# A change to a kernel

A Trainium2 kernel in raw Bass for eight cores. Each change is traced through the code before it is run; then its result is given, and at the end why.

## The inputs

From the reference program:

~~~python
kernel_name = 'mk_seq_postln_d1_jaxref_1024_168f1f'
def setup_inputs(seed: int = 0):
    np.random.seed(seed)
    _w = jnp.asarray
    def _L0_attn_setup():
        import jax, jax.numpy as jnp
        import numpy as np
        EMBED_DIM = 1024
        NUM_HEADS = 16
        HEAD_DIM = EMBED_DIM // NUM_HEADS
        def _kernel_exp(x):
            return jnp.exp(x - jnp.max(x, axis=-1, keepdims=True))
        key = jax.random.key(seed)
        ks = jax.random.split(key, 9)
        s = 1.0 / np.sqrt(EMBED_DIM)
        inp = {'x': jax.random.normal(ks[0], (4, 8192, EMBED_DIM), dtype=jnp.float32)}
        for i, name in enumerate(['q', 'k', 'v', 'o']):
            inp[f'W{name}'] = jax.random.uniform(ks[1 + 2 * i], (EMBED_DIM, EMBED_DIM), jnp.float32, -s, s)
            inp[f'b{name}'] = jax.random.uniform(ks[2 + 2 * i], (EMBED_DIM,), jnp.float32, -s, s)
        return inp
    _L0_attn_in = _L0_attn_setup()
    def _L0_ffn_setup():
        import jax, jax.numpy as jnp
        import numpy as np
        EPS = 1e-05
        def _quantize(W):
            gamma = jnp.mean(jnp.abs(W))
            return jnp.clip(jnp.round(W / (gamma + EPS)), -1.0, 1.0)
        key = jax.random.key(seed)
        k_x, k_w1, k_b1, k_w2, k_b2 = jax.random.split(key, 5)
        n_embd = 1024
        d_ff = 4 * n_embd
        B, S = (4, 4096)
        bound1 = 1.0 / np.sqrt(n_embd)
        bound2 = 1.0 / np.sqrt(d_ff)
        x = jax.random.normal(k_x, (B, S, n_embd), dtype=jnp.float32)
        W1 = jax.random.uniform(k_w1, (d_ff, n_embd), jnp.float32, -bound1, bound1)
        b1 = jax.random.uniform(k_b1, (d_ff,), jnp.float32, -bound1, bound1)
        W2 = jax.random.uniform(k_w2, (n_embd, d_ff), jnp.float32, -bound2, bound2)
        b2 = jax.random.uniform(k_b2, (n_embd,), jnp.float32, -bound2, bound2)
        return {'x': x, 'W1': W1, 'b1': b1, 'W2': W2, 'b2': b2}
    _L0_ffn_in = _L0_ffn_setup()
    _d = {
        "L0_attn_x": _L0_attn_in["x"],
        "L0_attn_Wq": _L0_attn_in["Wq"],
        "L0_attn_bq": _L0_attn_in["bq"],
        "L0_attn_Wk": _L0_attn_in["Wk"],
        "L0_attn_bk": _L0_attn_in["bk"],
        "L0_attn_Wv": _L0_attn_in["Wv"],
        "L0_attn_bv": _L0_attn_in["bv"],
        "L0_attn_Wo": _L0_attn_in["Wo"],
        "L0_attn_bo": _L0_attn_in["bo"],
        "L0_ffn_W1": _L0_ffn_in["W1"],
        "L0_ffn_b1": _L0_ffn_in["b1"],
        "L0_ffn_W2": _L0_ffn_in["W2"],
        "L0_ffn_b2": _L0_ffn_in["b2"],
    }
    _x0 = _d["L0_attn_x"]
    _d["L0_attn_x"] = jax.random.normal(jax.random.fold_in(jax.random.key(seed), 1), (16, 2048, 1024), dtype=_x0.dtype)
    del _x0
    return _d
~~~

## The kernel

This version passes the check below. Parts that the changes do not touch are left out, as marked.

~~~python
import numpy as np
import concourse.bass as bass
import concourse.mybir as mybir
from concourse.bass_utils import run_bass_kernel_spmd
# ... lines 5 to 12 stand in the diff
NCORES = 8
NSEQ = 2
S = 2048
D = 1024
H = 16
# ... lines 18 to 24 left out
NJ = 16
NPAIR = NG * NJ
NU = 16
EPS_LN = 1e-5
EPS_Q = 1e-5
EPS_DEN = 1e-6
# ... lines 31 to 39 stand in the diff
AT_WO = AT_M0 + 32768
AT_REST = AT_WO + 32768
SB_END = 212864
# ... lines 43 to 64 left out
    for P in range(NPAIR):
# ... lines 66 to 73 left out
def build_program():
    nc = bass.Bass("TRN2", target_bir_lowering=False)
    xfm = nc.dram_tensor("xfm", [NSEQ, NP, 128, S], F32, kind="ExternalInput").ap()
    xtm = nc.dram_tensor("xtm", [NSEQ, NT, 128, D], F32, kind="ExternalInput").ap()
    wqT = nc.dram_tensor("wqT", [NP, 128, D], F32, kind="ExternalInput").ap()
    wkT = nc.dram_tensor("wkT", [NP, 128, D], F32, kind="ExternalInput").ap()
    wvT = nc.dram_tensor("wvT", [NP, 128, D], F32, kind="ExternalInput").ap()
    woT = nc.dram_tensor("woT", [NP, 128, D], F32, kind="ExternalInput").ap()
    w1r = nc.dram_tensor("w1r", [F4C, 128, NP, 128], F32, kind="ExternalInput").ap()
    w2r = nc.dram_tensor("w2r", [F4C, 128, D], F32, kind="ExternalInput").ap()
    bqd = nc.dram_tensor("bqd", [D], F32, kind="ExternalInput").ap()
    bkd = nc.dram_tensor("bkd", [D], F32, kind="ExternalInput").ap()
    bvd = nc.dram_tensor("bvd", [D], F32, kind="ExternalInput").ap()
    bod = nc.dram_tensor("bod", [D], F32, kind="ExternalInput").ap()
    b1d = nc.dram_tensor("b1d", [128, F4C], F32, kind="ExternalInput").ap()
    b2d = nc.dram_tensor("b2d", [D], F32, kind="ExternalInput").ap()
    out = nc.dram_tensor("out", [NSEQ, NT, 128, D], F32, kind="ExternalOutput").ap()
    w1t = nc.dram_tensor("w1t", [NJ, 128, 7, 512], F8, kind="Internal").ap()
    w2t = nc.dram_tensor("w2t", [7, 128, NJ, 512], F8, kind="Internal").ap()
    x1td = nc.dram_tensor("x1td", [NG, 128, NP, 512], F32, kind="Internal").ap()
# ... lines 94 to 100 stand in the diff
            g = nc.sbuf_tensor(f"pad{at}_{specs[0][0]}", [128, at // 4], F32)
            g.__enter__()
            open_.append(g)
        size = at
        for name, shape, dt in specs:
# ... lines 106 to 108 left out
            size += -(-int(np.prod(shape[1:])) * {F32: 4, BF16: 2, F16: 2, F8: 1}[dt] // 32) * 32
        assert size <= end, (specs[0][0], size, end)
        for g in reversed(open_):
            g.__exit__(None, None, None)
        return got
    def two(m, name):
# ... lines 115 to 123 stand in the diff
              [(f"xgl{i}", [128, NP, 128], BF16) for i in range(4)])
    xg = [m[f"xg{i}"] for i in range(4)]
    xgl = [m[f"xgl{i}"] for i in range(4)]
# ... lines 127 to 133 left out
    m = stack(AT_REST, SB_END, [("wv_h", [128, NP, D], BF16), ("wv_l", [128, NP, D], BF16),
                                ("wrc0", [128, D], F32), ("wrc1", [128, D], F32),
                                ("bk_r", [128, D], F32), ("bv_r", [128, D], F32),
                                ("kkern0", [128, D], F32), ("kkern1", [128, D], F32),
# ... lines 138 to 144 stand in the diff
    m = stack(AT_M0, AT_WO, [("m0_h", [128, NP, D], BF16), ("m0_l", [128, NP, D], BF16)])
    mh, ml = [m["m0_h"], wo_h], [m["m0_l"], wo_l]
    m = stack(AT_REST, SB_END, [("bq_r", [128, D], F32), ("ksrep", [128, D], F32),
# ... lines 148 to 158 left out
                                ("nma0", [128, H], F32), ("nma1", [128, H], F32),
                                ("den0", [128, H], F32), ("den1", [128, H], F32),
# ... lines 161 to 164 left out
    m = stack(AT_WQ, AT_M0, [("xq0", [128, 4, 256], F32), ("xq1", [128, 4, 256], F32),
# ... lines 166 to 173 left out
    boph, bopl, s1p, u2p = [m["boph0"]], [m["bopl0"]], two(m, "s1p"), two(m, "u2p")
    m = stack(AT_M0, AT_REST, [("w1s", [128, NJ, 7, 4, 128], F8),
                               ("u3p0", [128, 256], F32), ("u3p1", [128, 256], F32)])
    w1s, u3p = m["w1s"], two(m, "u3p")
# ... lines 178 to 181 left out
    st11, st12, st21, st22 = (two(m, f"st{q}") for q in (11, 12, 21, 22))
# ... lines 183 to 204 left out
    ra, rb, lA12, lS4 = two(m, "ra"), two(m, "rb"), m["lA12"], m["lS4"]
# ... lines 206 to 209 left out
    lA22, s1u, u2u, u3u = m["lA22"], two(m, "s1u"), two(m, "u2u"), two(m, "u3u")
# ... lines 211 to 219 left out
    PB = [ps(f"p{i}") for i in range(8)]
    p0, p1, p2, p3, p4, p5, p6, p7 = PB
    mbank = (p2, p3, p4, p5)
    def mk(name):
        g = nc.semaphore(name)
        h = g.__enter__()
        held.append(g)
        return h
    def mks(name, n):
        return [mk(f"{name}{i}") for i in range(n)]
    d_bk, d_bv, d_b1, d_bq, d_bo, d_b2 = (mk(f"d_{n}") for n in ("bk", "bv", "b1", "bq", "bo", "b2"))
    d_xg, d_wrc, d_wsl, d_wsp, d_xt = mks("d_xg", 4), mks("d_wrc", 2), mks("d_wsl", 2), mks("d_wsp", 2), mks("d_xt", 2)
    d_gam, d_gamb, d_kso, d_ksr = mk("d_gam"), mk("d_gamb"), mk("d_kso"), mk("d_ksr")
    d_w1t, d_x1t, d_x1b = mk("d_w1t"), mks("d_x1t", 2), mks("d_x1b", 2)
    d_w1, d_xq, d_vsl, d_vst = mks("d_w1", 4), mks("d_xq", 4), mks("d_vsl", 2), mks("d_vst", 2)
    d_h11, d_h12, d_h21, d_h22 = mks("d_h11", 2), mks("d_h12", 2), mks("d_h21", 2), mks("d_h22", 2)
    d_w2, d_a11, d_a21, d_a12 = mks("d_w2", 4), mk("d_a11"), mk("d_a21"), mk("d_a12")
    d_a22, d_ra, d_rb = mks("d_a22", 2), mks("d_ra", 2), mks("d_rb", 2)
    d_oa, d_ob = mks("d_oa", 2), mks("d_ob", 2)
    g_con, g_kvz = mk("g_con"), mk("g_kvz")
    t_k, t_v, t_kv, t_gam, t_kst = mk("t_k"), mk("t_v"), mk("t_kv"), mk("t_gam"), mk("t_kst")
    t_q, t_kvt, t_m, t_qtr, t_o, t_x1 = mk("t_q"), mk("t_kvt"), mk("t_m"), mk("t_qtr"), mk("t_o"), mk("t_x1")
    t_p, t_u = mk("t_p"), mk("t_u")
    s_wkh, s_sph, s_kexp = mk("s_wkh"), mk("s_sph"), mk("s_kexp")
    s_kvt, s_mh, s_qexp, s_qTh, s_x1T, s_ln1 = (mk(f"s_{n}") for n in ("kvt", "mh", "qexp", "qTh", "x1T", "ln1"))
# ... lines 245 to 251 stand in the diff
    v_xtb, v_o, v_ln1, v_x1b = mk("v_xtb"), mk("v_o"), mk("v_ln1"), mk("v_x1b")
    v_db1, v_xt, v_xo, v_v2 = mk("v_db1"), mk("v_xt"), mk("v_xo"), mk("v_v2")
    v_u2, v_u3, v_c22, v_c21, v_c12 = mk("v_u2"), mk("v_u3"), mk("v_c22"), mk("v_c21"), mk("v_c12")
    v_lA11, v_lS2, v_lS3, v_lS1, v_lA22, v_lA12, v_lS4 = (
        mk(f"v_{n}") for n in ("lA11", "lS2", "lS3", "lS1", "lA22", "lA12", "lS4"))
    v_S1, v_S2, v_S3, v_S4 = mk("v_S1"), mk("v_S2"), mk("v_S3"), mk("v_S4")
    v_uu2, v_uu3, v_ln2 = mk("v_uu2"), mk("v_uu3"), mk("v_ln2")
    v_res = mk("v_res")
    v_c = mk("v_c")
# ... lines 261 to 272 left out
    def slab_free(u):
# ... lines 274 to 276 left out
        kind, k = uses[b][n - 1]
# ... lines 278 to 290 left out
    def load_slab(e, kind, k, src):
# ... lines 292 to 295 left out
        e.dma_start(out=wsl[b][:], in_=src).then_inc(slab_full((kind, k))[0], 16)
    def sync_program(e):
# ... lines 298 to 326 left out
        def load_rest(u):
# ... lines 328 to 331 left out
            e.dma_start(out=rb[u % 2][:], in_=x1bd[tb, :, :]).then_inc(d_rb[u % 2], 16)
            e.dma_start(out=ra[u % 2][:], in_=x1bd[ta, :, :]).then_inc(d_ra[u % 2], 16)
        e.dma_start(out=bk_r[:], in_=bkd[None, :].broadcast_to([128, D])).then_inc(d_bk, 16)
        e.dma_start(out=bv_r[:], in_=bvd[None, :].broadcast_to([128, D])).then_inc(d_bv, 16)
        e.dma_start(out=b1_c[:], in_=b1d[:, :]).then_inc(d_b1, 16)
# ... lines 337 to 341 left out
        for t in range(NTT):
            if t + 1 < NTT:
                load_x(e, t + 1)
            if t < NT:
# ... lines 346 to 353 stand in the diff
                for q in (2 * (t - NT), 2 * (t - NT) + 1):
                    load_slab(e, "q", q, slab_src(t - NT + NJ * (q % 2)))
        for n in range(3):
# ... lines 357 to 359 left out
        e.wait_ge(v_qc, 4 * NJ)
# ... lines 361 to 384 left out
        for P in range(NPAIR):
# ... lines 386 to 435 left out
    def tensor_program(e):
# ... lines 437 to 449 left out
        def kv(t):
# ... lines 451 to 455 left out
            for pr in range(8):
                off = (pr % 3) * 129
                last = e.matmul(PB[4 + pr // 3][:, off:off + 129],
# ... lines 459 to 461 left out
                                stop=(i == NT - 1 and (pr % 3 == 2 or pr == 7)))
            last.then_inc(t_kv, 1)
# ... lines 464 to 469 stand in the diff
            e.wait_ge(g_kvz, 16 * (si + 1))
            if si == 0:
# ... lines 472 to 474 left out
            for rr in range(2):
                for k in range(4):
                    pr = 4 * rr + k
                    last = e.transpose((p6, p7)[rr][:, k * 128:(k + 1) * 128],
                                       kvacc[si][:, pr * 129:pr * 129 + 128], ident[:])
# ... lines 480 to 536 left out
        def ffn1(P):
            g, j = divmod(P, NJ)
            banks = PB[4 * (P % 2):4 * (P % 2) + 4]
            for i in range(7):
                bank = banks[B1_BANK[i]]
                if i == 0:
# ... lines 543 to 548 left out
                    else:
                        e.wait_ge(s_h11, P - 1)
                elif i == 1 and P >= 2:
                    e.wait_ge(v_c21, P - 1)
                elif i == 2:
# ... lines 554 to 559 left out
                    else:
                        e.wait_ge(v_u3, P - 1)
                elif i == 3:
                    if P == 2:
                        e.wait_ge(s_x1T, 2 * NTT)
                    elif P >= 3:
                        e.wait_ge(v_c12, P - 1)
                elif i == 4:
                    e.wait_ge(s_s1, P + 1)
                elif i == 5:
                    e.wait_ge(v_u2, P + 1)
                elif i == 6:
                    e.wait_ge(v_c22, P + 1)
# ... lines 573 to 581 left out
        def ffn2(u):
# ... lines 583 to 585 left out
            for i in range(7):
# ... lines 587 to 592 left out
                if i == 0:
                    if u < 2:
                        e.wait_ge(s_h11, NPAIR - 1 + u)
                    else:
                        e.wait_ge(v_c, 4 * (u - 2) + 3)
                elif i == 1:
                    if u < 2:
                        e.wait_ge(v_c21, NPAIR - 1 + u)
                    else:
                        e.wait_ge(v_c, 4 * (u - 2) + 2)
                elif i == 2:
                    if u < 2:
                        e.wait_ge(v_u3, NPAIR - 1 + u)
                    else:
                        e.wait_ge(v_uu3, u - 1)
                elif i == 3:
                    if u < 2:
                        e.wait_ge(v_c12, NPAIR - 1 + u)
# ... lines 611 to 623 left out
        for t in range(NTT):
# ... lines 625 to 631 left out
            if t % NT:
                kv(t - 1)
            if t == NT - 1:
# ... lines 635 to 640 stand in the diff
            if t == NTT - 1:
                kv(t)
        for n in range(NTT + 2):
# ... lines 644 to 664 left out
        for P in range(NPAIR):
            if P == 2:
                e.wait_ge(v_u3, 1)
                e.wait_ge(v_c12, 1)
# ... lines 669 to 672 left out
    def scalar_program(e):
        def split_hi(k):
# ... lines 675 to 677 left out
            e.activation(wh[:, c, :], wsl[b][:], AF.Identity).then_inc(s_sph, 1)
        def kv_hi(si):
# ... lines 680 to 683 left out
            for rr in range(2):
                e.wait_ge(t_kvt, 2 * si + rr + 1)
                e.activation(kvTh[:, 4 * rr:4 * rr + 4, :].rearrange("p a b -> p (a b)"), (p6, p7)[rr][:, :],
                             AF.Identity).then_inc(s_kvt, 1)
        def m_hi(si):
            for k in range(16):
                pr, hf = divmod(k, 2)
                e.wait_ge(t_m, 16 * si + k + 1)
                e.activation(mh[si][:, pr, hf * 512:hf * 512 + 512], mbank[k % 4][:, :], AF.Identity).then_inc(s_mh, 1)
# ... lines 693 to 695 left out
        def q_hi(n):
            for rr in range(2):
# ... lines 698 to 700 left out
                e.activation(qTh[n % 2][:, 4 * rr:4 * rr + 4, :].rearrange("p a b -> p (a b)"), (p4, p5)[rr][:, :],
                             AF.Identity).then_inc(s_qTh, 1)
        def x1_turned(n):
            banks = (p2, p3) if n == NTT - 1 else (p6, p7)
            for rr in range(2):
# ... lines 706 to 708 left out
                e.activation(x1T[n % 2][:, 4 * rr:4 * rr + 4, :].rearrange("p a b -> p (a b)"), banks[rr][:, :],
                             AF.Identity).then_inc(s_x1T, 1)
        def ln1_sum(n):
            b = n % 2
            e.wait_ge(v_o, 2 * n + 2)
            e.activation(junk[:], x1[b][:], AF.Identity, accum_out=lnt[:, b:b + 1]).then_inc(s_ln1, 1)
        def ln1_rest(n):
# ... lines 716 to 722 left out
            e.activation(lnt[:, 8 + b:9 + b], lnt[:, 6 + b:7 + b], AF.Ln, bias=epsc[:, 0:1]).then_inc(s_ln1, 1)
            e.wait_ge(s_ln1, 6 * n + 3)
            e.activation(lnt[:, 10 + b:11 + b], lnt[:, 8 + b:9 + b], AF.Exp, scale=-0.5).then_inc(s_ln1, 1)
            e.wait_ge(s_ln1, 6 * n + 4)
            e.activation(lnt[:, 12 + b:13 + b], lnt[:, 2 + b:3 + b], AF.Identity,
                         scale=lnt[:, 10 + b:11 + b]).then_inc(s_ln1, 1)
            e.wait_ge(s_ln1, 6 * n + 5)
            e.activation(x1[b][:], x1[b][:], AF.Identity, bias=lnt[:, 12 + b:13 + b],
                         scale=lnt[:, 10 + b:11 + b]).then_inc(s_ln1, 1)
        def x_operand_hi(g, i):
# ... lines 733 to 747 left out
            e.activation(boph[g % 2][:, i, :, :], src[:], AF.Identity).then_inc(s_xo, 1)
        def f1_start(P):
            b = P % 2
# ... lines 751 to 757 stand in the diff
            bt, jj = divmod(P, 4)
            e.wait_ge(t_p, 7 * P + 5)
# ... lines 760 to 768 stand in the diff
            e.wait_ge(v_c21, P + 1)
            e.activation(st21[bt % 2][:, :, jj, :], st21[bt % 2][:, :, jj, :], AF.Relu,
                         bias=db1[:, j:j + 1]).then_inc(s_h21, 1)
        def ln2_sums(u):
            b = u % 2
            e.wait_ge(v_c, 4 * u + 2)
            e.activation(junk2[:], rb[b][:], AF.Identity, accum_out=lnt2[:, 1:2]).then_inc(s_ln2, 1)
            e.wait_ge(v_c, 4 * u + 4)
            e.wait_ge(s_ln2, 8 * u + 1)
            e.activation(junk2[:], ra[b][:], AF.Identity, accum_out=lnt2[:, 0:1]).then_inc(s_ln2, 1)
        def ln2_rest(u):
            b = u % 2
            e.wait_ge(v_ln2, 4 * u + 2)
            e.activation(junk2[:], rb[b][:], AF.Square, scale=LN2_SQ, bias=lnt2[:, 5:6],
                         accum_out=lnt2[:, 7:8]).then_inc(s_ln2, 1)
            e.wait_ge(s_ln2, 8 * u + 3)
            e.activation(junk2[:], ra[b][:], AF.Square, scale=LN2_SQ, bias=lnt2[:, 4:5],
# ... lines 786 to 789 left out
            e.activation(lnt2[:, 10:12], lnt2[:, 8:10], AF.Exp, scale=-0.5).then_inc(s_ln2, 1)
            e.wait_ge(v_ln2, 4 * u + 4)
            e.activation(rb[b][:], rb[b][:], AF.Identity, bias=lnt2[:, 13:14], scale=lnt2[:, 11:12]).then_inc(s_ln2, 1)
            e.activation(ra[b][:], ra[b][:], AF.Identity, bias=lnt2[:, 12:13], scale=lnt2[:, 10:11]).then_inc(s_ln2, 1)
        for c in range(NP):
            e.wait_ge(d_wrc[c % 2], 16 * (c // 2 + 1))
            e.activation(wk_h[:, c, :], wrc[c % 2][:], AF.Identity).then_inc(s_wkh, 1)
# ... lines 797 to 827 left out
        for P in range(NPAIR):
# ... lines 829 to 837 left out
        for u in range(NU):
# ... lines 839 to 844 left out
            e.activation(s1u[b][:], PB[4 * b][:, :], AF.Identity).then_inc(s_us1, 1)
# ... lines 846 to 849 left out
    def vector_program(e):
# ... lines 851 to 854 left out
        def x_lo(n):
            e.wait_ge(d_xg[n % 4], 16 * (n // 4 + 1))
            e.tensor_tensor(xgl[n % 4][:], xg[n % 4][:], xgh[n % 4], op=OP.subtract).then_inc(v_xl, 1)
        def split_lo(k):
# ... lines 859 to 861 left out
            e.scalar_tensor_tensor(wl[:, c, :], wsl[b][:], 1.0, wh[:, c, :],
                                   op0=OP.mult, op1=OP.subtract).then_inc(v_spl, 1)
        def gamma_slab(g):
            e.wait_ge(*slab_full(("gam", g)))
            e.tensor_reduce(absps[:, g:g + 1], wsl[g % 2][:], axis=AX.X, op=OP.add,
                            apply_absolute_value=True).then_inc(v_gam, 1)
        def gamma_end():
# ... lines 869 to 883 stand in the diff
                e.wait_ge(*slab_full(("q", q)))
                if q == 0:
                    e.wait_ge(v_thr, 4)
                else:
                    e.wait_ge(v_qt, q)
                e.tensor_scalar(scr0[:], wsl[r][:], thr[:, 1:2], None, op0=OP.is_lt,
                                saturate=False).then_inc(v_qlt, 1)
                e.wait_ge(v_qlt, q + 1)
# ... lines 892 to 895 left out
                e.scalar_tensor_tensor(dst, wsl[r][:].rearrange("p (a b) -> p a b", a=2), thr[:, 0:1],
                                       scr0[:].rearrange("p (a b) -> p a b", a=2),
                                       op0=OP.is_gt, op1=OP.subtract, saturate=False).then_inc(v_qt, 1)
            e.wait_ge(v_qt, 2 * j + 2)
            e.tensor_tensor(qout[:, W1_S1, :], qout[:, W1_A21, :], qout[:, W1_A22, :], op=OP.add,
                            saturate=False).then_inc(v_qc, 1)
            e.tensor_tensor(qout[:, W1_S3, :], qout[:, W1_A11, :], qout[:, W1_A21, :], op=OP.subtract,
                            saturate=False).then_inc(v_qc, 1)
            e.wait_ge(v_qc, 4 * j + 1)
            e.tensor_tensor(qout[:, W1_S2, :], qout[:, W1_S1, :], qout[:, W1_A11, :], op=OP.subtract,
                            saturate=False).then_inc(v_qc, 1)
            e.wait_ge(v_qc, 4 * j + 3)
            e.tensor_tensor(qout[:, W1_S4, :], qout[:, W1_A12, :], qout[:, W1_S2, :], op=OP.subtract,
                            saturate=False).then_inc(v_qc, 1)
        def quant_w2(k):
# ... lines 911 to 919 left out
            elif step in (1, 3):
# ... lines 921 to 924 left out
                e.scalar_tensor_tensor(dst, vsl[r][:].rearrange("p (a b) -> p a b", a=2), thr[:, 2:3],
                                       vscr[:].rearrange("p (a b) -> p a b", a=2),
                                       op0=OP.is_gt, op1=OP.subtract, saturate=False).then_inc(v_v2, 1)
# ... lines 928 to 932 left out
        def boundary(si):
# ... lines 934 to 941 left out
            e.tensor_copy(ksrow[:, :], p7[0:8, 0:128]).then_inc(v_ksr, 1)
        def kv_lo(si):
            for rr in range(2):
                e.wait_ge(s_kvt, 2 * si + rr + 1)
                e.scalar_tensor_tensor(kvTl[:, 4 * rr:4 * rr + 4, :].rearrange("p a b -> p (a b)"),
                                       (p6, p7)[rr][:, :], 1.0,
                                       kvTh[:, 4 * rr:4 * rr + 4, :].rearrange("p a b -> p (a b)"),
                                       op0=OP.mult, op1=OP.subtract).then_inc(v_kvt, 1)
        def m_lo(si):
            for k in range(16):
# ... lines 952 to 954 left out
                e.scalar_tensor_tensor(ml[si][:, pr, cols], mbank[k % 4][:, :], 1.0, mh[si][:, pr, cols],
                                       op0=OP.mult, op1=OP.subtract).then_inc(v_ml, 1)
        def q_out(n):
# ... lines 958 to 960 left out
            for hf, bank in ((0, p0), (1, p1)):
                e.scalar_tensor_tensor(qb[n % 2][:, hf * 512:hf * 512 + 512], bank[:, :], 1.0,
                                       bq_r[:, hf * 512:hf * 512 + 512], op0=OP.mult, op1=OP.add).then_inc(v_qev, 1)
        def q_max(n):
            b = n % 2
            e.wait_ge(v_qev, 2 * n + 2)
            e.tensor_reduce(one(nm[b]), heads(qb[b]), axis=AX.X, op=OP.max, negate=True).then_inc(v_qmax, 1)
# ... lines 968 to 970 left out
            e.tensor_tensor(heads(qs[b]), heads(qb[b]), one(nm[b]).broadcast_to([128, H, HD]),
                            op=OP.add).then_inc(v_qsub, 1)
        def q_norm(n):
# ... lines 974 to 977 left out
            e.tensor_tensor(qb[b][:], qs[b][:], ksrep[:], op=OP.mult).then_inc(v_qd, 1)
            e.wait_ge(v_qd, 4 * n + 1)
            e.tensor_reduce(one(den[b]), heads(qb[b]), axis=AX.X, op=OP.add).then_inc(v_qd, 1)
            e.wait_ge(v_qd, 4 * n + 2)
            e.tensor_scalar(den[b][:], den[b][:], EPS_DEN, None, op0=OP.add).then_inc(v_qd, 1)
            e.wait_ge(v_qd, 4 * n + 3)
            e.reciprocal(den[b][:], den[b][:]).then_inc(v_qd, 1)
            e.wait_ge(v_qd, 4 * n + 4)
            e.tensor_tensor(heads(qs[b]), heads(qs[b]), one(den[b]).broadcast_to([128, H, HD]),
                            op=OP.mult).then_inc(v_qn, 1)
        def q_lo(n):
            for rr in range(2):
                e.wait_ge(s_qTh, 2 * n + rr + 1)
                e.scalar_tensor_tensor(qTl[n % 2][:, 4 * rr:4 * rr + 4, :].rearrange("p a b -> p (a b)"),
                                       (p4, p5)[rr][:, :], 1.0,
                                       qTh[n % 2][:, 4 * rr:4 * rr + 4, :].rearrange("p a b -> p (a b)"),
                                       op0=OP.mult, op1=OP.subtract).then_inc(v_qTl, 1)
        def residual_bias(n):
# ... lines 996 to 998 left out
            e.tensor_tensor(xt[n % 2][:], xt[n % 2][:], bo_r[:], op=OP.add).then_inc(v_xtb, 1)
        def o_out(n):
# ... lines 1001 to 1005 left out
            for hf, bank in ((0, p2), (1, p3)):
                e.scalar_tensor_tensor(x1[b][:, hf * 512:hf * 512 + 512], bank[:, :], 1.0,
                                       xt[b][:, hf * 512:hf * 512 + 512], op0=OP.mult, op1=OP.add).then_inc(v_o, 1)
        def ln1_mean(n):
            b = n % 2
            e.wait_ge(s_ln1, 6 * n + 1)
            e.tensor_scalar(lnt[:, 2 + b:3 + b], lnt[:, b:b + 1], -1.0 / D, None, op0=OP.mult).then_inc(v_ln1, 1)
            e.tensor_scalar(lnt[:, 4 + b:5 + b], lnt[:, b:b + 1], -(D ** -1.5), None, op0=OP.mult).then_inc(v_ln1, 1)
        def x1_bias(n):
# ... lines 1015 to 1020 left out
            e.tensor_tensor(x1b[b][:], x1[b][:], b2_r[:], op=OP.add).then_inc(v_x1b, 1)
        def x_operand(g, k):
            if k in (0, 1, 3, 6):
                if k == 0:
                    e.wait_ge(d_xq[0], 16 * (g + 1))
                    e.wait_ge(d_xq[1], 16 * (g + 1))
                    e.tensor_tensor(tT1[:], xq[1][:], xq[0][:], op=OP.subtract).then_inc(v_xt, 1)
                elif k == 1:
                    e.wait_ge(d_xq[3], 16 * (g + 1))
                    e.wait_ge(v_xt, 4 * g + 1)
                    e.tensor_tensor(tT2[:], xq[3][:], tT1[:], op=OP.subtract).then_inc(v_xt, 1)
                elif k == 3:
                    e.tensor_tensor(tT3[:], xq[3][:], xq[1][:], op=OP.subtract).then_inc(v_xt, 1)
                else:
                    e.wait_ge(d_xq[2], 16 * (g + 1))
                    e.wait_ge(v_xt, 4 * g + 2)
                    e.tensor_tensor(tN4[:], xq[2][:], tT2[:], op=OP.subtract).then_inc(v_xt, 1)
            else:
# ... lines 1039 to 1041 left out
                e.tensor_tensor(bopl[g % 2][:, i, :, :], src[:], boph[g % 2][:, i, :, :],
                                op=OP.subtract).then_inc(v_xo, 1)
        def f1_out(P):
            b = P % 2
            bt, jj = divmod(P, 4)
            k1, k64, k7, k5 = PB[4 * b:4 * b + 4]
            def st(a):
                return a[bt % 2][:, :, jj, :]
            def sq(a):
# ... lines 1051 to 1071 stand in the diff
        def h_a11(u):
            e.wait_ge(d_a11, 16 * (u + 1))
            if u:
                e.wait_ge(t_u, 7 * (u - 1) + 1)
            low(lA11, fA11, v_lA11)
        def h_s3(u):
# ... lines 1078 to 1081 left out
            e.scalar_tensor_tensor(fS3[:], fA21[:], 0.0, fA11[:], op0=OP.max, op1=OP.subtract).then_inc(v_S3, 1)
# ... lines 1083 to 1085 left out
        def h_s1(u):
# ... lines 1087 to 1089 left out
            e.scalar_tensor_tensor(fS1[:], fA21[:], 0.0, fA22[u % 2][:], op0=OP.max, op1=OP.add).then_inc(v_S1, 1)
        def h_s2(u):
            e.wait_ge(v_S1, u + 1)
            e.tensor_tensor(fS2[:], fS1[:], fA11[:], op=OP.subtract).then_inc(v_S2, 1)
# ... lines 1094 to 1108 left out
        def h_s4(u):
            e.wait_ge(v_S2, u + 1)
            e.wait_ge(t_u, 7 * u) if u else e.wait_ge(t_p, 7 * NPAIR)
            e.tensor_tensor(fS4[:], fA12[:], fS2[:], op=OP.subtract).then_inc(v_S4, 1)
# ... lines 1113 to 1115 left out
        def ln2_mean(u):
            e.wait_ge(s_ln2, 8 * u + 2)
            e.tensor_scalar(lnt2[:, 2:4], lnt2[:, 0:2], -1.0 / D, None, op0=OP.mult).then_inc(v_ln2, 1)
            e.tensor_scalar(lnt2[:, 4:6], lnt2[:, 0:2], -LN2_SQ / D, None, op0=OP.mult).then_inc(v_ln2, 1)
        def ln2_var(u):
            e.wait_ge(s_ln2, 8 * u + 4)
            e.tensor_scalar(lnt2[:, 6:8], lnt2[:, 6:8], 1.0 / (D * LN2_SQ * LN2_SQ), EPS_LN,
                            op0=OP.mult, op1=OP.add).then_inc(v_ln2, 1)
        def ln2_shift(u):
            e.wait_ge(s_ln2, 8 * u + 6)
            e.tensor_tensor(lnt2[:, 12:14], lnt2[:, 2:4], lnt2[:, 10:12], op=OP.mult).then_inc(v_ln2, 1)
        def c12_out(u):
# ... lines 1128 to 1134 stand in the diff
            e.wait_ge(t_u, 7 * u + 2)
            e.wait_ge(s_us1, u + 1)
            e.scalar_tensor_tensor(u2u[b][:], PB[4 * b + 1][:, :], 1.0, s1u[b][:],
# ... lines 1138 to 1144 stand in the diff
            e.scalar_tensor_tensor(u3u[b][:], PB[4 * b + 2][:, :], 1.0, u2u[b][:],
# ... lines 1146 to 1169 stand in the diff
            e.wait_ge(s_wkh, c + 1)
            e.scalar_tensor_tensor(wk_l[:, c, :], wrc[c % 2][:], 1.0, wk_h[:, c, :],
                                   op0=OP.mult, op1=OP.subtract).then_inc(v_wkl, 1)
            split_lo(c)
        for t in range(NTT):
# ... lines 1175 to 1185 left out
                quant_w1(i)
            e.wait_ge(t_k, t + 1)
            if t == 0:
# ... lines 1189 to 1195 stand in the diff
                                   op0=OP.mult, op1=OP.add).then_inc(v_kev, 1)
            e.scalar_tensor_tensor(kkern[kb][:, 512:1024], p1[:, :], 1.0, bk_r[:, 512:1024],
                                   op0=OP.mult, op1=OP.add).then_inc(v_kev, 1)
# ... lines 1199 to 1201 left out
            e.tensor_reduce(one(nm1), heads(kkern[kb]), axis=AX.X, op=OP.max, negate=True).then_inc(v_kmax, 1)
            e.wait_ge(v_kmax, t + 1)
            e.tensor_tensor(heads(kkern[kb]), heads(kkern[kb]), one(nm1).broadcast_to([128, H, HD]),
                            op=OP.add).then_inc(v_ksub, 1)
# ... lines 1206 to 1209 left out
            e.scalar_tensor_tensor(vh[:, 0:4, 0:128], p2[:, :], 1.0, bv_r[:, 0:512],
                                   op0=OP.mult, op1=OP.add).then_inc(v_vev, 1)
            e.scalar_tensor_tensor(vh[:, 4:8, 0:128], p3[:, :], 1.0, bv_r[:, 512:1024],
# ... lines 1213 to 1218 stand in the diff
        x_lo(NTT)
        x_lo(NTT + 1)
        boundary(1)
# ... lines 1222 to 1257 left out
        for P in range(NPAIR):
# ... lines 1259 to 1316 left out
    def gpsimd_program(e):
# ... lines 1318 to 1320 left out
        def boundary(si):
# ... lines 1322 to 1334 left out
            e.dma_start(out=ksum_hbm[si, :].rearrange("(a b) -> a b", a=8), in_=ksrow[:, :]).then_inc(d_kso, 16)
        def store_h(bt):
            g, jb = divmod(bt, 4)
            for q, st, done, sem in ((0, st11, s_h11, d_h11), (3, st22, s_h22, d_h22),
                                     (1, st21, s_h21, d_h21), (2, st12, v_c12, d_h12)):
                e.wait_ge(done, 4 * bt + 4)
                e.dma_start(out=hd[g, q, :, :, 4 * jb:4 * jb + 4, :].rearrange("s p j t -> p s j t"),
                            in_=st[bt % 2][:]).then_inc(sem[bt % 2], 16)
        e.memset(ident[:], 0.0).then_inc(g_con, 1)
        e.wait_ge(g_con, 1)
        e.affine_select(out=ident[:], in_=ident[:], compare_op=OP.not_equal, fill=1.0, base=0,
# ... lines 1346 to 1350 left out
        e.memset(epsc[:], EPS_LN).then_inc(g_con, 1)
        for c in range(NP):
            split_load(c)
        for t in range(8):
# ... lines 1355 to 1361 stand in the diff
            e.dma_start(out=w1t[j, :, :, :], in_=qout[:, 1:8, :]).then_inc(d_w1t, 16)
        boundary(1)
        for n in range(NTT):
# ... lines 1365 to 1369 left out
        for P in range(NPAIR):
# ... lines 1371 to 1378 left out
        for u in range(NU):
# ... lines 1380 to 1382 left out
            e.dma_start(out=out[tb // NT, tb % NT, :, :], in_=rb[b][:]).then_inc(d_ob[b], 16)
            e.wait_ge(s_ln2, 8 * u + 8)
            e.dma_start(out=out[ta // NT, ta % NT, :, :], in_=ra[b][:]).then_inc(d_oa[b], 16)
        for b in range(2):
# ... lines 1387 to 1391 left out
            e.wait_ge(d_h12[b], 16 * NPAIR // 8)
            e.wait_ge(d_h21[b], 16 * NPAIR // 8)
            e.wait_ge(d_h22[b], 16 * NPAIR // 8)
# ... lines 1395 to 1401 stand in the diff
            sync_program(e)
        @block.tensor
# ... lines 1404 to 1452 left out
    return np.concatenate(parts, axis=0).reshape(16, S, D)
~~~

## The check

Each version is built for the chip and then run in the instruction-level simulator with its race detector on. The run must end, and the outputs must be finite and agree with the reference within bounds. A version can fail by a data race, a semaphore race, a deadlock, NaN or inf, wrong values, a read of memory that it has not written, or a refusal by the build. The simulator fills memory that was never written with NaN and refuses most reads of bytes that still belong to an earlier tile.

## Change 1, to the kernel above

~~~diff
--- before.py
+++ after.py
@@ -5,8 +5,8 @@
 from concourse.alu_op_type import AluOpType
 F32 = mybir.dt.float32
 BF16 = mybir.dt.bfloat16
+F16 = mybir.dt.float16
 F8 = mybir.dt.float8e4
-F16 = mybir.dt.float16
 AF = mybir.ActivationFunctionType
 AX = mybir.AxisListType
 OP = AluOpType
@@ -31,9 +31,11 @@
 NW1 = F4 * D
 NW2 = D * F4
 LN2_SQ = 1.0 / 512
+H_LIN = 1100.0
+H_FULL = 2.0 ** 20
 NSLAB = 64
 AT_COM = 0
-AT_WQ = 1312
+AT_WQ = 1376
 AT_XG = AT_WQ + 32768
 AT_KV = AT_XG + 24576
 AT_M0 = AT_KV + 8256
@@ -94,7 +96,7 @@
     x1bd = nc.dram_tensor("x1bd", [NTT, 128, D], F32, kind="Internal").ap()
     hd = nc.dram_tensor("hd", [NG, 4, 2, 128, NJ, 128], F32, kind="Internal").ap()
     ksum_hbm = nc.dram_tensor("ksum_hbm", [NSEQ, D], F32, kind="Internal").ap()
-    gam_hbm = nc.dram_tensor("gam_hbm", [2, 1], F32, kind="Internal").ap()
+    gam_hbm = nc.dram_tensor("gam_hbm", [3, 1], F32, kind="Internal").ap()
     def stack(at, end, specs):
         got, open_ = {}, []
         if at:
@@ -115,9 +117,9 @@
         return [m[name + "0"], m[name + "1"]]
     m = stack(AT_COM, AT_WQ, [("ident", [128, 128], F32), ("b1_c", [128, F4C], F32), ("db1", [128, NJ], F32),
                               ("thr", [128, 4], F32), ("gsum2", [2, 1], F32), ("epsc", [128, 1], F32),
-                              ("ksrow", [8, 128], F32)])
-    ident, b1_c, db1, thr, gsum2, epsc, ksrow = (
-        m[n] for n in ("ident", "b1_c", "db1", "thr", "gsum2", "epsc", "ksrow"))
+                              ("ksrow", [8, 128], F32), ("bmx", [1, 1], F32), ("hs", [128, 2], F32)])
+    ident, b1_c, db1, thr, gsum2, epsc, ksrow, bmx, hs = (
+        m[n] for n in ("ident", "b1_c", "db1", "thr", "gsum2", "epsc", "ksrow", "bmx", "hs"))
     m = stack(AT_WQ, AT_XG, [("wq_h", [128, NP, D], BF16), ("wq_l", [128, NP, D], BF16)])
     wq_h, wq_l = m["wq_h"], m["wq_l"]
     m = stack(AT_XG, AT_KV, [(f"xg{i}", [128, NP, 128], F32) for i in range(4)] +
@@ -138,7 +140,7 @@
                                 ("vprime0", [128, 8 * 129], F32), ("vprime1", [128, 8 * 129], F32),
                                 ("wsl0", [128, D], F32), ("wsl1", [128, D], F32),
                                 ("scr0", [128, D], F8), ("qout", [128, 8, 512], F8),
-                                ("nm1", [128, H], F32), ("absps", [128, 72], F32)])
+                                ("nm1", [128, H], F32), ("absps", [128, 80], F32)])
     wv_h, wv_l, bk_r, bv_r = m["wv_h"], m["wv_l"], m["bk_r"], m["bv_r"]
     wrc, kkern, vprime, wsl = two(m, "wrc"), two(m, "kkern"), two(m, "vprime"), two(m, "wsl")
     scr0, qout, nm1, absps = m["scr0"], m["qout"], m["nm1"], m["absps"]
@@ -245,7 +247,7 @@
     s_s1, s_h11, s_h21, s_h22, s_xo = mk("s_s1"), mk("s_h11"), mk("s_h21"), mk("s_h22"), mk("s_xo")
     s_us1, s_ln2 = mk("s_us1"), mk("s_ln2")
     v_xl, v_wkl, v_spl, v_gam = mk("v_xl"), mk("v_wkl"), mk("v_spl"), mk("v_gam")
-    v_gfin, v_thr, v_qlt, v_qt, v_qc = mk("v_gfin"), mk("v_thr"), mk("v_qlt"), mk("v_qt"), mk("v_qc")
+    v_gfin, v_bmx, v_thr, v_qlt, v_qt, v_qc = mk("v_gfin"), mk("v_bmx"), mk("v_thr"), mk("v_qlt"), mk("v_qt"), mk("v_qc")
     v_kev, v_kmax, v_ksub, v_vev = mk("v_kev"), mk("v_kmax"), mk("v_ksub"), mk("v_vev")
     v_kvev, v_ksr, v_kvt, v_ml = mk("v_kvev"), mk("v_ksr"), mk("v_kvt"), mk("v_ml")
     v_qev, v_qmax, v_qsub, v_qd, v_qn, v_qTl = (mk(f"v_{n}") for n in ("qev", "qmax", "qsub", "qd", "qn", "qTl"))
@@ -346,8 +348,8 @@
                 for g in range(4 * t, 4 * t + 4):
                     load_slab(e, "gam", g, slab_src(g))
                 if t == NT - 1:
-                    for k in range(2):
-                        e.wait_ge(d_gam, 16)
+                    e.wait_ge(d_gam, 32)
+                    for k in range(3):
                         e.dma_start(out=absps[:, 66 + k:67 + k],
                                     in_=gam_hbm[k, :][None, :].broadcast_to([128, 1])).then_inc(d_gamb, 16)
             else:
@@ -464,6 +466,7 @@
         def boundary(si):
             e.wait_ge(v_kvev, 3 * si + 3)
             e.wait_ge(v_gfin, 3)
+            e.wait_ge(v_bmx, 2)
             e.transpose(p7[0:8, 0:128], kvacc[si][:].rearrange("p (a b) -> p a b", b=129)[:, :, 128],
                         ident[:]).then_inc(t_kst, 1)
         def kv_transposed(si):
@@ -635,6 +638,8 @@
                 e.wait_ge(v_gfin, 2)
                 e.wait_ge(g_con, 4)
                 e.transpose(p7[0:2, 0:128], absps[:, 64:66], ident[:]).then_inc(t_gam, 1)
+                e.wait_ge(v_bmx, 1)
+                e.transpose(p7[0:1, 128:256], absps[:, 72:73], ident[:]).then_inc(t_gam, 1)
                 kv(t)
             if t == NT:
                 boundary(0)
@@ -751,7 +756,9 @@
             e.wait_ge(t_p, 7 * P + 1)
             if P >= 2:
                 e.wait_ge(v_u2, P - 1)
-            e.activation(s1p[b][:], PB[4 * b][:, 0:256], AF.Identity,
+            if P == 0:
+                e.wait_ge(v_db1, 2)
+            e.activation(s1p[b][:], PB[4 * b][:, 0:256], AF.Identity, scale=hs[:, 1:2],
                          bias=b1_c[:, P % NJ:P % NJ + 1]).then_inc(s_s1, 1)
         def f1_rest(P):
             b, j = P % 2, P % NJ
@@ -760,9 +767,7 @@
             if bt >= 2 and jj == 0:
                 e.wait_ge(d_h11[bt % 2], 16 * (bt // 2))
             e.activation(st11[bt % 2][:, :, jj, :], PB[4 * b][:, 0:256].rearrange("p (s t) -> p s t", t=128),
-                         AF.Relu, bias=b1_c[:, j:j + 1]).then_inc(s_h11, 1)
-            if P == 0:
-                e.wait_ge(v_db1, 1)
+                         AF.Relu, scale=hs[:, 1:2], bias=b1_c[:, j:j + 1]).then_inc(s_h11, 1)
             e.wait_ge(v_c22, P + 1)
             e.activation(st22[bt % 2][:, :, jj, :], st22[bt % 2][:, :, jj, :], AF.Relu,
                          bias=db1[:, j:j + 1]).then_inc(s_h22, 1)
@@ -869,15 +874,26 @@
             e.wait_ge(v_gam, NSLAB)
             e.tensor_reduce(absps[:, 64:65], absps[:, 0:32], axis=AX.X, op=OP.add).then_inc(v_gfin, 1)
             e.tensor_reduce(absps[:, 65:66], absps[:, 32:64], axis=AX.X, op=OP.add).then_inc(v_gfin, 1)
-            e.wait_ge(t_gam, 1)
+            e.wait_ge(t_gam, 2)
             e.tensor_reduce(gsum2[:, 0:1], p7[0:2, 0:128], axis=AX.X, op=OP.add).then_inc(v_gfin, 1)
-            e.wait_ge(d_gamb, 32)
+            e.tensor_reduce(bmx[:, 0:1], p7[0:1, 128:256], axis=AX.X, op=OP.max).then_inc(v_bmx, 1)
+            e.wait_ge(d_gamb, 48)
             for k, nw in ((0, NW1), (1, NW2)):
                 e.tensor_scalar(thr[:, 2 * k:2 * k + 1], absps[:, 66 + k:67 + k], 0.5 / nw, 0.5 * EPS_Q,
                                 op0=OP.mult, op1=OP.add).then_inc(v_thr, 1)
                 e.wait_ge(v_thr, 2 * k + 1)
                 e.tensor_scalar(thr[:, 2 * k + 1:2 * k + 2], thr[:, 2 * k:2 * k + 1], -1.0, None,
                                 op0=OP.mult).then_inc(v_thr, 1)
+        def hidden_scale():
+            e.tensor_scalar(hs[:, 0:1], absps[:, 68:69], H_LIN, 1.0 / H_FULL, op0=OP.add, op1=OP.mult).then_inc(v_thr, 1)
+            e.wait_ge(v_thr, 5)
+            e.tensor_scalar(hs[:, 0:1], hs[:, 0:1], 1.0, None, op0=OP.max).then_inc(v_thr, 1)
+            e.wait_ge(v_thr, 6)
+            e.reciprocal(hs[:, 1:2], hs[:, 0:1]).then_inc(v_thr, 1)
+            e.wait_ge(v_thr, 7)
+            e.tensor_scalar(b1_c[:], b1_c[:], hs[:, 1:2], None, op0=OP.mult).then_inc(v_db1, 1)
+            e.wait_ge(v_db1, 1)
+            e.tensor_tensor(db1[:], b1_c[:, NJ:2 * NJ], b1_c[:, 0:NJ], op=OP.subtract).then_inc(v_db1, 1)
         def quant_w1(j):
             for r in range(2):
                 q = 2 * j + r
@@ -1051,21 +1067,21 @@
                 return a[:, 0:256].rearrange("p (s t) -> p s t", t=128)
             e.wait_ge(t_p, 7 * P + 2)
             e.wait_ge(s_s1, P + 1)
-            e.scalar_tensor_tensor(u2p[b][:], k64[:, 0:256], 1.0, s1p[b][:], op0=OP.mult, op1=OP.add).then_inc(v_u2, 1)
+            e.scalar_tensor_tensor(u2p[b][:], k64[:, 0:256], hs[:, 1:2], s1p[b][:], op0=OP.mult, op1=OP.add).then_inc(v_u2, 1)
             e.wait_ge(t_p, 7 * P + 3)
             e.wait_ge(v_u2, P + 1)
-            e.scalar_tensor_tensor(u3p[b][:], k7[:, 0:256], 1.0, u2p[b][:], op0=OP.mult, op1=OP.add).then_inc(v_u3, 1)
+            e.scalar_tensor_tensor(u3p[b][:], k7[:, 0:256], hs[:, 1:2], u2p[b][:], op0=OP.mult, op1=OP.add).then_inc(v_u3, 1)
             e.wait_ge(t_p, 7 * P + 4)
             e.wait_ge(v_u3, P + 1)
             if bt >= 2 and jj == 0:
                 e.wait_ge(d_h22[bt % 2], 16 * (bt // 2))
                 e.wait_ge(d_h21[bt % 2], 16 * (bt // 2))
                 e.wait_ge(d_h12[bt % 2], 16 * (bt // 2))
-            e.scalar_tensor_tensor(st(st22), sq(k5), 1.0, sq(u3p[b]), op0=OP.mult, op1=OP.add).then_inc(v_c22, 1)
+            e.scalar_tensor_tensor(st(st22), sq(k5), hs[:, 1:2], sq(u3p[b]), op0=OP.mult, op1=OP.add).then_inc(v_c22, 1)
             e.wait_ge(t_p, 7 * P + 6)
-            e.scalar_tensor_tensor(st(st21), sq(k64), 1.0, sq(u3p[b]), op0=OP.mult, op1=OP.add).then_inc(v_c21, 1)
+            e.scalar_tensor_tensor(st(st21), sq(k64), hs[:, 1:2], sq(u3p[b]), op0=OP.mult, op1=OP.add).then_inc(v_c21, 1)
             e.wait_ge(t_p, 7 * P + 7)
-            e.scalar_tensor_tensor(st(st12), sq(k5), 1.0, sq(u2p[b]), op0=OP.mult, op1=OP.add).then_inc(v_c12, 1)
+            e.scalar_tensor_tensor(st(st12), sq(k5), hs[:, 1:2], sq(u2p[b]), op0=OP.mult, op1=OP.add).then_inc(v_c12, 1)
         def low(dst, f, sem):
             e.tensor_tensor(dst[:], f[:], cut(f, "p c (t two) -> p c t two")[:, :, :, 1],
                             op=OP.subtract).then_inc(sem, 1)
@@ -1128,7 +1144,7 @@
             b = u % 2
             e.wait_ge(t_u, 7 * u + 7)
             e.wait_ge(v_res, 3 * u + 1)
-            e.scalar_tensor_tensor(ra[b][:, 512:1024], PB[4 * b + 3][:, :], 1.0, ra[b][:, 512:1024],
+            e.scalar_tensor_tensor(ra[b][:, 512:1024], PB[4 * b + 3][:, :], hs[:, 0:1], ra[b][:, 512:1024],
                                    op0=OP.mult, op1=OP.add).then_inc(v_c, 1)
         def u2_out(u):
             b = u % 2
@@ -1138,7 +1154,8 @@
                                    op0=OP.mult, op1=OP.add).then_inc(v_uu2, 1)
             e.wait_ge(v_uu2, u + 1)
             e.wait_ge(d_ra[b], 16 * (u // 2 + 1))
-            e.tensor_tensor(ra[b][:, 512:1024], ra[b][:, 512:1024], u2u[b][:], op=OP.add).then_inc(v_res, 1)
+            e.scalar_tensor_tensor(ra[b][:, 512:1024], u2u[b][:], hs[:, 0:1], ra[b][:, 512:1024],
+                                   op0=OP.mult, op1=OP.add).then_inc(v_res, 1)
         def u3_out(u):
             b = u % 2
             e.wait_ge(t_u, 7 * u + 3)
@@ -1146,24 +1163,26 @@
                                    op0=OP.mult, op1=OP.add).then_inc(v_uu3, 1)
             e.wait_ge(v_uu3, u + 1)
             e.wait_ge(d_rb[b], 16 * (u // 2 + 1))
-            e.tensor_tensor(rb[b][:, 512:1024], rb[b][:, 512:1024], u3u[b][:], op=OP.add).then_inc(v_res, 1)
-            e.tensor_tensor(rb[b][:, 0:512], rb[b][:, 0:512], u3u[b][:], op=OP.add).then_inc(v_res, 1)
+            e.scalar_tensor_tensor(rb[b][:, 512:1024], u3u[b][:], hs[:, 0:1], rb[b][:, 512:1024],
+                                   op0=OP.mult, op1=OP.add).then_inc(v_res, 1)
+            e.scalar_tensor_tensor(rb[b][:, 0:512], u3u[b][:], hs[:, 0:1], rb[b][:, 0:512],
+                                   op0=OP.mult, op1=OP.add).then_inc(v_res, 1)
         def c22_out(u):
             b = u % 2
             e.wait_ge(t_u, 7 * u + 4)
             e.wait_ge(v_res, 3 * u + 2)
-            e.scalar_tensor_tensor(rb[b][:, 512:1024], PB[4 * b + 3][:, :], 1.0, rb[b][:, 512:1024],
+            e.scalar_tensor_tensor(rb[b][:, 512:1024], PB[4 * b + 3][:, :], hs[:, 0:1], rb[b][:, 512:1024],
                                    op0=OP.mult, op1=OP.add).then_inc(v_c, 1)
         def c21_out(u):
             b = u % 2
             e.wait_ge(t_u, 7 * u + 5)
             e.wait_ge(v_res, 3 * u + 3)
-            e.scalar_tensor_tensor(rb[b][:, 0:512], PB[4 * b + 1][:, :], 1.0, rb[b][:, 0:512],
+            e.scalar_tensor_tensor(rb[b][:, 0:512], PB[4 * b + 1][:, :], hs[:, 0:1], rb[b][:, 0:512],
                                    op0=OP.mult, op1=OP.add).then_inc(v_c, 1)
         def c11_out(u):
             b = u % 2
             e.wait_ge(t_u, 7 * u + 6)
-            e.scalar_tensor_tensor(ra[b][:, 0:512], PB[4 * b][:, :], 1.0, ra[b][:, 0:512],
+            e.scalar_tensor_tensor(ra[b][:, 0:512], PB[4 * b][:, :], hs[:, 0:1], ra[b][:, 0:512],
                                    op0=OP.mult, op1=OP.add).then_inc(v_c, 1)
         x_lo(0)
         for c in range(NP):
@@ -1189,7 +1208,8 @@
                 e.wait_ge(d_bk, 16)
                 e.wait_ge(d_bv, 16)
                 e.wait_ge(d_b1, 16)
-                e.tensor_tensor(db1[:], b1_c[:, NJ:2 * NJ], b1_c[:, 0:NJ], op=OP.subtract).then_inc(v_db1, 1)
+                e.tensor_reduce(absps[:, 72:73], b1_c[:], axis=AX.X, op=OP.max,
+                                apply_absolute_value=True).then_inc(v_bmx, 1)
             if t >= 2:
                 e.wait_ge(t_kv, t - 1)
             e.scalar_tensor_tensor(kkern[kb][:, 0:512], p0[:, :], 1.0, bk_r[:, 0:512],
@@ -1213,6 +1233,7 @@
                                    op0=OP.mult, op1=OP.add).then_inc(v_vev, 1)
             if t == NT - 1:
                 gamma_end()
+                hidden_scale()
             if t == NT:
                 boundary(0)
                 quant_w1(0)
@@ -1355,7 +1376,9 @@
             split_load(8 + 2 * t)
             split_load(9 + 2 * t)
         e.wait_ge(v_gfin, 3)
-        e.dma_start(out=gam_hbm[:, :], in_=gsum2[:, :]).then_inc(d_gam, 16)
+        e.dma_start(out=gam_hbm[0:2, :], in_=gsum2[:, :]).then_inc(d_gam, 16)
+        e.wait_ge(v_bmx, 2)
+        e.dma_start(out=gam_hbm[2:3, :], in_=bmx[:, :]).then_inc(d_gam, 16)
         boundary(0)
         for j in range(NJ):
             e.wait_ge(v_qc, 4 * (j + 1))
@@ -1395,7 +1418,7 @@
             e.wait_ge(d_vst[b], 16 * NJ // 2)
         e.wait_ge(d_w1t, 16 * NJ)
         e.wait_ge(d_kso, 32)
-        e.wait_ge(d_gam, 16)
+        e.wait_ge(d_gam, 32)
     with nc.Block() as block:
         @block.sync
         def _(e):
~~~

### Trace

1. The diff in order.
- `F16` is defined one line earlier. `H_LIN`, `H_FULL` are added and `AT_WQ` goes from 1312 to 1376, which moves every later region by 64 bytes.
- `gam_hbm` grows to [3, 1]; `bmx` [1,1] and `hs` [128,2] join the common region; `absps` grows from 72 to 80 columns; semaphore `v_bmx` is new.
- Sync waits `d_gam` 32 and issues three broadcasts into `absps` 66..68.
- Tensor: `boundary` also waits `v_bmx` 2; a second transpose goes into `p7[0:1, 128:256]`.
- Scalar: `f1_start` waits `v_db1` 2 at P = 0; `s1p` and `st11` take `scale=hs[:, 1:2]`; the old `v_db1` wait goes.
- Vector: `gamma_end` waits `t_gam` 2 and `d_gamb` 48 and writes `bmx`; `hidden_scale` is new; `f1_out` multiplies by `hs[:, 1:2]`, the FFN2 outputs by `hs[:, 0:1]`; at t = 0 a max reduce replaces the `db1` subtraction.
- GpSimd: two DMAs into `gam_hbm`; final `d_gam` wait is 32.

2. Common region, in bytes: ident 512, b1_c 128 (32 columns, as `b1_c[:, NJ:2 * NJ]` and NJ = 16 suggest), db1 64, thr 32, gsum2 32, epsc 32, ksrow 512 gives 1312, the old constant. `bmx` and `hs` each round to 32, giving 1376. It fits exactly.

3. Space above. AT_XG = 34144, AT_KV = 58720, AT_M0 = 66976, AT_WO = 99744, AT_REST = 132512; 212864 − 132512 = 80352. The first stack there: wv 32768, wrc 8192, bk/bv 8192, kkern 8192, vprime 8256, wsl 8192, scr0 1024, qout 4096, nm1 64, absps 320, total 79296. It fits. The other stacks from AT_REST to SB_END have omitted entries, so their totals cannot be formed; they lose 64 bytes. Regions between moved bases keep their lengths.

4. The maximum of |b1|. At t = 0 vector waits `d_b1` 16, then writes `absps[:, 72:73]`, `v_bmx` = 1. Gamma slabs write columns 0..63, the sums 64 and 65, the DMAs 66..68. No overlap; 72 is inside 80.

5. Does the second transpose disturb the first? Both land in p7, quadrant 0. The Trainium skill's PSUM page says a first-matmul flag clears bits over the bank, not data, and packed transposes with that flag are fine since nothing accumulates. Columns 0..127 keep their data. Shape: [128,1] in, [1,128] out, fp32, legal. `kv` uses `PB[4 + pr // 3]`, pr 0..7, so banks 4..6; p7 is not touched.

6. Does vector read p7 while PE writes it? `e.wait_ge(t_gam, 2)` precedes both reduces, and each transpose adds one. The next printed PE write to p7 is `boundary`, behind `e.wait_ge(v_gfin, 3)` and `e.wait_ge(v_bmx, 2)`. Those are the increments of the two reads. No bank conflict.

7. Can the new waits form a cycle at t = 15? Vector issues `v_gfin` 1 and 2 and waits `t_gam` 2. PE waits `v_gfin` 2 and `v_bmx` 1, the latter made at t = 0, and issues both transposes before `kv(t)`. Vector then makes `v_gfin` 3 and `v_bmx` 2 and waits `d_gamb` 48. GpSimd waits `v_gfin` 3, starts DMA one, waits `v_bmx` 2, starts DMA two: `d_gam` reaches 32. Sync has issued slabs 60..63 before `e.wait_ge(d_gam, 32)`, then sends three DMAs, 3 × 16 = 48. Each wait is fed by something already issuable; the chain ends.

8. Two DMAs share `d_gam`. The DMA page warns that a partial count can be met by another DMA's early increments. The printed waits are both 32, the full sum of the two, so neither can pass early. The same holds for `d_gamb`: 48 is all three. Rows 0:2 and 2:3 are disjoint, and the DRAM read follows the full count. `gsum2` is complete by `v_gfin` 3, `bmx` by `v_bmx` 2.

9. `hidden_scale` on the vector queue, where a same-engine read after write needs a wait. `v_thr` is 4 at entry at most. hs[0] written, 5, waited; max in place, 6, waited; reciprocal into hs[1], 7, waited; `b1_c` scaled in place, `v_db1` 1, waited; `db1` written, `v_db1` 2. Each dependent pair has a wait equal to the total of increments issued. `absps[:, 68:69]` is read after `d_gamb` 48. `quant_w1(0)` runs at t = 16 and its wait of 4 stays satisfied.

10. Overwriting `b1_c` in place: who still reads the old values? The t = 0 reduce had completed, since `v_bmx` 1 fed the transpose awaited through `t_gam` 2. The printed scalar readers are in FFN1. `f1_start(0)` now waits `v_db1` 2 before its activation, which covers hs, scaled `b1_c` and `db1`. Is the removed wait in `f1_rest` missed? `f1_rest(0)` reads `PB[0]` after `t_p` 5, and PE's fifth product is behind `e.wait_ge(s_s1, P + 1)`, hence after `f1_start(0)` issued `s_s1`; if the omitted scalar loop put rest before start it would already have stalled there. So the earlier wait covers it.

11. Reuse of the absps bytes by a later stack. The only new late reads are column 68, completed by `v_thr` 5, and 72, completed by `t_gam` 2. Both are awaited on vector before any quantisation; sync's phase change is behind `e.wait_ge(v_qc, 4 * NJ)`. That orders them.

12. Vector reads of hs in `f1_out` and the FFN2 outputs follow `v_thr` 6 and 7, waited on the same queue. A [P, 1] fp32 SBUF pointer scalar with one PSUM and one SBUF tensor is legal, as is a pointer scale beside a pointer bias on ScalarE. Only one tensor input comes from PSUM in each.

13. Algebra. Let a = hs[1]. s1p = a·k1 + a·b1; u2 = a·k64 + s1p; u3 = a·k7 + u2; c22, c21 = a·k + u3; c12 = a·k5 + u2; c11 = relu(a·k1 + a·b1); db1 carries a. All four hidden blocks carry a exactly once, and Relu commutes with a positive factor. In FFN2, u2u and u3u stay unscaled (`1.0, s1u`, `1.0, u2u`), and each enters `ra` or `rb` through hs[0]; the direct bank terms c12, c22, c21, c11 also take hs[0]. Each residual term receives the factor once.

14. The magnitude: |b1| ≤ 1/32, so (0.03125 + 1100)/2^20 is about 0.00105, raised to 1.0 by the max. hs = (1, 1), and all results equal the old ones. No division by zero or overflow arises.

15. Counts in the changed FFN2 helpers: `u2_out` still adds one to `v_res`, `u3_out` two, so `3 * u + 1..3` hold: u = 0 gives 1, 2, 3; u = 15 gives 46, 47, 48. `v_c` still rises four per u. The in-place add on `rb[:, 512:1024]` in `c22_out` stays behind `v_res` 3u + 2.

16. Weighing: no fault was found. The riskiest new access is the second transpose into p7, closed by `e.wait_ge(t_gam, 2)` on vector and `e.wait_ge(v_bmx, 2)` before the next PE write there. In-place scaling of `b1_c` is next, closed by `e.wait_ge(v_db1, 2)`. What remains is the 64 bytes taken from stacks whose entries are not printed. The forecast is that the version passes.

Verdict before the run: it passes the check (chance of passing: 92 in 100).

### Result

The version passed the check. It also gave the right result on a Trainium2 chip.

## Why change 1 passed

A near version failed with a data race:

~~~text
PsumBankConflict: PSUM bank conflict (core 0): DVE READ(p7) and the earlier PE WRITE(p7) both use PSUM bank 7, partitions 0-31, and nothing orders them: the earlier instruction is PE instruction #1658 and engine DVE is only synchronized with PE instructions through #1657.
Prior Instruction I-2583 :  PE Matmult out=[dt.float32@p7_set+128:[[512, 1], [1, 128]]] in=[dt.float32@ident_set:[[128, 128], [1, 128]], dt.float32@absps_set+72:[[80, 128], [1, 1]]] start_tensor_calc=True stop_tensor_calc=True is_transpose=True tile_size=(128, 32) tile_position=(0, 0)  update:S[t_gam]++1
[cut]
~~~

From that version to this one:

~~~diff
--- before.py
+++ after.py
@@ -467,4 +467,5 @@
             e.wait_ge(v_kvev, 3 * si + 3)
             e.wait_ge(v_gfin, 3)
+            e.wait_ge(v_bmx, 2)
             e.transpose(p7[0:8, 0:128], kvacc[si][:].rearrange("p (a b) -> p a b", b=129)[:, :, 128],
                         ident[:]).then_inc(t_kst, 1)
@@ -874,7 +875,6 @@
             e.tensor_reduce(absps[:, 64:65], absps[:, 0:32], axis=AX.X, op=OP.add).then_inc(v_gfin, 1)
             e.tensor_reduce(absps[:, 65:66], absps[:, 32:64], axis=AX.X, op=OP.add).then_inc(v_gfin, 1)
-            e.wait_ge(t_gam, 1)
+            e.wait_ge(t_gam, 2)
             e.tensor_reduce(gsum2[:, 0:1], p7[0:2, 0:128], axis=AX.X, op=OP.add).then_inc(v_gfin, 1)
-            e.wait_ge(t_gam, 2)
             e.tensor_reduce(bmx[:, 0:1], p7[0:1, 128:256], axis=AX.X, op=OP.max).then_inc(v_bmx, 1)
             e.wait_ge(d_gamb, 48)
~~~

The easiest place to break is bank p7 at t = NT - 1. PE now issues two transposes there, into `p7[0:2, 0:128]` and `p7[0:1, 128:256]`, each adding one to `t_gam`, and vector reads both results. `e.wait_ge(t_gam, 2)` stands before both reduces, so no read begins while the second transpose may still be writing. On the other side `boundary` holds `e.wait_ge(v_bmx, 2)`, so PE's next printed write to p7 follows the second read.

The near version waited `e.wait_ge(t_gam, 1)` before the `gsum2` reduce and reached 2 only afterwards. Its message names the PE transpose of `absps_set+72` into `p7_set+128`, instruction #1658, with DVE synchronized only through #1657. The DVE reader carries no id, but it is the `gsum2` reduce: that reduce follows only `t_gam` 1, while the `bmx` reduce follows `t_gam` 2. The columns are disjoint, yet the bank and partitions 0-31 are shared.

The rule comes from the message and the PSUM page: two engines may not use one bank and quadrant at once, whatever the addresses. The page adds that the chip raises an error on it. The `boundary` wait on `v_bmx` names the `bmx` read of the same bank directly: `v_gfin` 3 covers only the `gsum2` read, though `e.wait_ge(v_kvev, 3 * si + 3)`, fed by vector copies issued after `gamma_end`, covers the `bmx` read too. No message shows that second pair (not run).

The trace in hindsight. The forecast was right. Step 6 decided it: both reduces follow `t_gam` 2, and `boundary` waits for `v_gfin` 3 and `v_bmx` 2, the increments of the two reads. Step 5 treated shared-bank data preservation and step 6 the engine overlap, the point on which the near version failed. Recounted: 1312 + 64 = 1376; the first AT_REST stack is 79296 of 80352 bytes; `d_gamb` 3 × 16 = 48; `v_res` ends at 48. Steps 3 and 16 left open the later stacks with unprinted entries; the build and pass settle that they fit. Steps 10 and 11 leaned on printed readers of `b1_c` and on unprinted loop order; the simulator's pass found no race there.

To carry over. When a second PE write is added to a PSUM bank that another engine reads, check that the reader's first access waits for the last write to that bank and quadrant, or that the added write waits for that access, even at disjoint columns, and that PE's next write there waits for the last read.
